# A change to a kernel

A Trainium2 kernel in raw Bass. Each change is traced through the code before it is run; then its result is given, and at the end why.

## The inputs

From the reference program:

~~~python
kernel_name = 'mk_flamingo_gated_d1_seqx_r4_2a80f2'
~~~

The reference program's inputs, by name, type and shape:

~~~text
x: float32 [4, 512, 512]
itok_BxS_13_99985: int32 [4, 512]
ctx_2048: float32 [4, 512, 512]
g_xattn: float32 [1]
g_ffn: float32 [1]
L0_ffn_gate_w: float32 [2048, 512]
L0_ffn_gate_b: float32 [2048]
L0_ffn_val_w: float32 [2048, 512]
L0_ffn_val_b: float32 [2048]
L0_ffn_out_w: float32 [512, 2048]
L0_ffn_out_b: float32 [512]
~~~

## The kernel

This version passes the check below. Parts that the changes do not touch are left out, as marked.

~~~python
import concourse.bass as bass
from concourse import mybir
from contextlib import ExitStack
def gated_block(nc, x, token_ids, ctx_w, g_xattn, g_ffn, gate_w, gate_b, val_w, val_b, out_w, out_b, out):
    f32, f16, bf16 = mybir.dt.float32, mybir.dt.float16, mybir.dt.bfloat16
    i32, u32 = mybir.dt.int32, mybir.dt.uint32
    ALU, ACT, AX = mybir.AluOpType, mybir.ActivationFunctionType, mybir.AxisListType
    P = 128
    B, S, D = x.shape
    N = B * S
    E = ctx_w.shape[0]
    KD = D // P
    H = gate_w.shape[1] // KD
    TILES = N // P
    UNITS = TILES + E - 1
    COLS = N // P
    PER_EXPERT = 25000 // E
    HC = H // D
    G = H // P
    EPS = 1e-5
    MAGIC = 12582912.0
    H_SCALE, W_SCALE, GU_SCALE = 64.0, 256.0, 4.0
    QMAX = 127.0
    CEIL = MAGIC * P
    OFF = 2 * N
    XG, XT, XS, YS = 6, 8, 3, 4
    MEAN, RSTD, TOKEN, ROW = D, D + 1, D + 2, D + 3
    XR = 11
    ZROW = H + 8
    EARLY = 8
    BOTH = range(EARLY, EARLY + E - 1)
    GAMMA_SLOT = (5, 10, 14)
    PAIRS = 3 * G // 2
    SUMMED = (0, 0, 2, 5, 8, 10, 13, 15, 16, 17, 18, 20, 22, 24, 24, 24, 24, 24, 24)
    ROUNDED = (0, 0, 0, 0, 0, 0, 2, 4, 6, 8, 8, 9, 10, 12, 14, 16, 20, 24, 24, 24, 24)
    SIGNED = (0, 0, 0, 0, 0, 0, 0, 1, 3, 5, 7, 8, 9, 10, 12, 14, 16, 17, 18)
    EARLY_SLOT = 15
    H_DMA = range(9, 17)
    WARM = 20
    HOT = (0, 8, COLS)
    COPIED = (1, 2, 4, 3, 5, 6)
    PIECES = E * KD // 2
    LOW_DVE = (E - 1) * KD // 2
    x_rows = x.rearrange("b s d -> (b s) d")
    out_rows = out.rearrange("b s d -> (b s) d")
    tok_v = token_ids.rearrange("b (q c) -> (b q) c", c=COLS)
    x1_low = nc.dram_tensor("x1_low", (EARLY * P, ROW), f32, kind="Internal").ap()
    x1_high = nc.dram_tensor("x1_high", (N - EARLY * P, ROW), f32, kind="Internal").ap()
    ctx = ExitStack()
    with ctx:
        def sb(name, shape, dt):
            return ctx.enter_context(nc.sbuf_tensor(name, shape, dt))
        def sem(name):
            return ctx.enter_context(nc.semaphore(name))
        raw = sb("raw", [P, 3 * G, D], f32)
        raw_flat = raw[:, :, :].rearrange("p g d -> p (g d)")
        tern = sb("tern", [P, 3 * G, D], bf16)
        w_both = sb("w_both", [P, E * KD * D], f32)
        w_hi, w_lo = (w_both[:, i * E * KD * D // 2:(i + 1) * E * KD * D // 2].bitcast(f16).rearrange("p (n d) -> p n d", d=D)
                      for i in range(2))
        xg = sb("xg", [P, XG, D], f32)
        h_sb = sb("h_sb", [P, D], f32)
        h16 = h_sb[:, :].bitcast(f16)
        h_next = tern[:, 2 * G + 12:2 * G + 14, :].rearrange("p g d -> p (g d)").bitcast(f32)
        def h_of(j):
            return h_next if isinstance(j, int) and j == H_DMA[-1] + 1 else h_sb[:, :]
        gu_sb = sb("gu_sb", [P, D], f32)
        turned = sb("turned", [P, 4, D], f16)
        hTs = [(turned[:, 0, :], turned[:, 1, :]), tuple(tern[:, 2 * G + i, :].bitcast(f16) for i in (4, 5))]
        hT_dma = tern[:, 2 * G + 6:2 * G + 10, :].bitcast(f16).rearrange("p (b i) d -> p b i d", b=2)
        guT_hi, guT_lo = turned[:, 2, :], turned[:, 3, :]
        x1_sb = sb("x1_sb", [P, XS, ROW], f32)
        ident32 = sb("ident32", [P, P], f32)
        ident16 = sb("ident16", [P, P], bf16)
# ... lines 75 to 123 left out
        def areas_of(region):
            at = 0
            def area(n, dt=f32):
                nonlocal at
                v = region[:, at:at + n]
                at += n
                assert at <= region.shape[1]
                return v if dt == f32 else v.bitcast(dt)
            return area
# ... lines 133 to 148 left out
        banks = ctx.enter_context(nc.psum_tensor("banks", [P, 8, D], f32))
        bank = [banks[:, i, :] for i in range(8)]
        hT_ps, a_ps, guT_ps, y_ps = bank[0:4]
# ... lines 152 to 155 left out
        def a_of(j):
            return bank[7] if isinstance(j, int) and j == 1 else a_ps
        first_hT = hT_ps[:, 0:D // 2], guT_ps[:, 0:D // 2]
        def hT_of(j):
            if isinstance(j, int) and j in H_DMA:
                return tuple(hT_dma[:, j % 2, i, :] for i in range(2))
            return hTs[isinstance(j, int) and j == 1]
# ... lines 163 to 166 left out
        def o_of(t):
            return {TILES - 3: bank[5], TILES - 2: bank[2]}.get(t, o_ps)
# ... lines 169 to 173 left out
        consts_made, consts32, consts16 = sem("consts_made"), sem("consts32"), sem("consts16")
# ... lines 175 to 180 left out
        unit_hot_made, units_named, silu_first = sem("unit_hot_made"), sem("units_named"), sem("silu_first")
        whi_made, wlo_made = sem("whi_made"), sem("wlo_made")
        tanh_made, yscale_made = sem("tanh_made"), sem("yscale_made")
        gathered = [sem(f"gathered{n}") for n in range(XG)]
        scattered = [sem(f"scattered{n}") for n in range(XS)]
        rstd_made = sem("rstd_made")
        unit_bn, unit_aggr, x1_bn, x1_stats, eps_added, tile_rstds = (
            sem("unit_bn"), sem("unit_aggr"), sem("x1_bn"), sem("x1_stats"), sem("eps_added"), sem("tile_rstds"))
        wlo_pool, w_scaled, w_copied = sem("wlo_pool"), sem("w_scaled"), sem("w_copied")
        h_turned, hTlo_half = sem("h_turned"), sem("hTlo_half")
        h_half, hT_half, hThi_half = sem("h_half"), sem("hT_half"), sem("hThi_half")
        h_made, hT_done, hThi_made, hTlo_made = sem("h_made"), sem("hT_done"), sem("hThi_made"), sem("hTlo_made")
        a_done, silu_made, gu_made = sem("a_done"), sem("silu_made"), sem("gu_made")
        guT_done, guThi_made, guTlo_made = sem("guT_done"), sem("guThi_made"), sem("guTlo_made")
        y_done, x1_made = sem("y_done"), sem("x1_made")
        abs_summed, gam_done, gam_step, gam_made = sem("abs_summed"), sem("gam_done"), sem("gam_step"), sem("gam_made")
        rounded, signed = sem("rounded"), sem("signed")
        bias_loaded = sem("bias_loaded")
        x1_loaded = [sem(f"x1_loaded{n}") for n in range(XT)]
# ... lines 200 to 203 left out
        zmax_made, z_step, zs_made, zq_made, zi_made, z_turned, z_read = (
            sem("zmax_made"), sem("z_step"), sem("zs_made"), *([sem(f"{name}{half}") for half in range(2)] for name in (
                "zq_made", "zi_made", "z_turned", "z_read")))
        xs2_made, zs2_made, outgam_made, bias_scaled = sem("xs2_made"), sem("zs2_made"), sem("outgam_made"), sem("bias_scaled")
        z_floor = sem("z_floor")
        z_turned_ps, z_turned_last = ([sem(f"{name}{half}") for half in range(2)] for name in ("z_turned_ps", "z_turned_last"))
        shift_step, shifts = sem("shift_step"), sem("shifts")
        o_done, o_made, biased, stored = sem("o_done"), sem("o_made"), sem("biased"), [sem(f"stored{n}") for n in range(YS)]
        o_last = sem("o_last")
        block = ctx.enter_context(nc.Block(no_gpsimd_drain=True))
        def flat(ap):
            return ap.rearrange("p a b -> p (a b)")
        @block.sync
        def _(sp):
            sp.dma_start(tok[:, :], tok_v).then_inc(tok_loaded, 16)
            def load_expert(e):
                sp.dma_start(flat(raw[:, 2 * G + KD * e:2 * G + KD * (e + 1), :]), ctx_w[e, :, :]).then_inc(ctx_loaded[e], 16)
            for e in range(E - 1):
                load_expert(e)
            sp.dma_start(gates[:, 0:1], g_xattn.partition_broadcast(P)).then_inc(gates_loaded, 16)
            sp.dma_start(gates[:, 1:2], g_ffn.partition_broadcast(P)).then_inc(gates_loaded, 16)
            sp.wait_ge(gathered[0], 16)
            load_expert(E - 1)
            def gathers_landed(j):
                sp.wait_ge(gathered[j % XG], 16 * (j // XG + 1))
            def turn_h(j):
                sp.wait_ge(hTlo_made, j + 1)
                if j >= H_DMA[0] + 2:
                    sp.wait_ge(a_done, j - 1)
                sp.dma_start_transpose(hT_dma[:, j % 2, :, :].rearrange("p i (k m) -> p (i k) m", m=P), h16).then_inc(h_turned, 16)
            def load_weights(n):
                m, q = n // 4, n % 4
                if n == 8:
                    sp.wait_ge(whi_made, PIECES)
                    sp.wait_ge(w_copied, LOW_DVE)
                    sp.wait_ge(wlo_pool, PIECES - LOW_DVE)
                w = (gate_w, val_w, out_w)[m]
                sp.dma_start(flat(raw[:, m * G + 4 * q:m * G + 4 * q + 4, :]), w[:, q * H:(q + 1) * H]).then_inc(raw_loaded[n], 16)
            def stored_units(count):
                for n in range(XS):
                    sp.wait_ge(scattered[n], 16 * ((count + XS - 1 - n) // XS))
            def load_rows(t):
                if t >= XR:
                    sp.wait_ge(stored[(t - XR) % YS], 16 * ((t - XR) // YS + 1))
                rows = x1_low[t * P:(t + 1) * P, :] if t < EARLY else x1_high[(t - EARLY) * P:(t - EARLY + 1) * P, :]
                sp.dma_start(x1_in[:, t % XR, :], rows).then_inc(x1_loaded[t % XT], 16)
            def turn_x(t):
                sp.wait_ge(xi_made, t + 1)
                if t >= 2:
                    sp.wait_ge(v_done, 2 * (t - 1))
                sp.dma_start_transpose(xiT[:, t % 2, :, :], xi).then_inc(x_turned, 16)
            def turn_z(t, half):
                sp.wait_ge(zi_made[half], t + 1)
                if t == 0:
                    sp.wait_ge(x1_made, UNITS)
                if t >= 2:
                    sp.wait_ge(z_read[half], t - 1)
                sp.dma_start_transpose(ziT[:, t % 2, half * G // 2:(half + 1) * G // 2, :],
                                       zi[:, half * H // 2:(half + 1) * H // 2]).then_inc(z_turned[half], 16)
# ... lines 263 to 274 left out
            stored_units(EARLY)
            sp.wait_ge(low_scattered, 16 * len(BOTH))
            load_rows(0)
            load_rows(1)
# ... lines 279 to 307 left out
        def _(pool):
            nc.gpsimd.memset(one[:, :], 1.0).then_inc(consts32, 1)
            for ap, pattern, first, step in ((iota_minus, [[-1, P]], 0, 0), (iota_id, [[1, COLS]], 1, COLS)):
                nc.gpsimd.iota(ap, pattern=pattern, base=first, channel_multiplier=step,
# ... lines 312 to 322 left out
            for ap, pattern, first, step in ((iota_unit, [[P, UNITS]], 0, 0), (iota_place, [[P, UNITS]], 0, 1)):
                nc.gpsimd.iota(ap, pattern=pattern, base=first, channel_multiplier=step,
                               allow_small_or_imprecise_dtypes=True).then_inc(consts32, 1)
            for ap, value in ((halves[:, 0, :], -0.5), (halves[:, 1, :], EPS),
                              (magic[:, 0:1], MAGIC), (magic[:, 1:2], -MAGIC), (ones32[:, :], 1.0)):
                nc.gpsimd.memset(ap, value).then_inc(consts32, 1)
            pool.wait_ge(consts32, 2)
            nc.gpsimd.tensor_scalar(iota_raised, iota_unit, CEIL, None, ALU.add).then_inc(units_raised, 1)
            pool.wait_ge(consts_made, 3)
            nc.gpsimd.tensor_copy(ident16[:, :], ident32[:, :]).then_inc(consts16, 1)
            def gather(j):
                if j >= XG:
                    pool.wait_ge(x1_made, j - XG + 1)
                nc.gpsimd.indirect_dma_start(
                    out=xg[:, j % XG, :], out_offset=None, in_=x_rows,
                    in_offset=bass.IndirectOffsetOnAxis(ap=gather_at[:, j:j + 1], axis=0)).then_inc(gathered[j % XG], 16)
            def scatter_to(j, rows, high, scattered_to):
                nc.gpsimd.indirect_dma_start(
                    out=rows, out_offset=bass.IndirectOffsetOnAxis(ap=scatter_at[:, high, j:j + 1], axis=0),
                    in_=x1_sb[:, j % XS, :], in_offset=None, bounds_check=rows.shape[0] - 1, oob_is_err=False,
                ).then_inc(scattered_to, 16)
# ... lines 344 to 356 left out
            def scatter_places():
                pool.wait_ge(places_read, 1)
                for k in range(1, E):
                    nc.gpsimd.tensor_tensor(place_of, place_of, shift[:, k - 1, :], ALU.subtract).then_inc(place_step, 1)
                    pool.wait_ge(place_step, k)
                nc.gpsimd.tensor_copy(scatter_at[:, 0, :], place_of).then_inc(scatter_ready, 1)
            eps_adds = [0]
            def rstd_of(var, to, eps, minus_half, eps_const, made):
                nc.gpsimd.tensor_tensor(eps, var, eps_const, ALU.add).then_inc(eps_added, 1)
                eps_adds[0] += 1
                pool.wait_ge(eps_added, eps_adds[0])
                nc.gpsimd.tensor_tensor(to, eps, minus_half, ALU.pow).then_inc(made, 1)
            def unit_rstd(j):
                pool.wait_ge(unit_aggr, j + 1)
                if j >= 2:
                    pool.wait_ge(h_made, j - 1)
                n = j % 2
                rstd_of(mean_var[:, n, 1:2], rstd[:, n:n + 1], var_eps[:, 0, n:n + 1], halves[:, 0, 0:1], halves[:, 1, 0:1], rstd_made)
            rstds = [0]
            def tile_rstd(t):
                pool.wait_ge(x1_loaded[t % XT], 16 * (t // XT + 1))
                of = x1_in[:, t % XR, RSTD:RSTD + 1]
                rstd_of(of, of, var_eps[:, 1, 0:1], halves[:, 0, 0:1], halves[:, 1, 0:1], tile_rstds)
                rstds[0] += 1
                pool.wait_ge(tile_rstds, rstds[0])
                mean = x1_in[:, t % XR, MEAN:MEAN + 1]
                nc.gpsimd.tensor_scalar(mean, mean, of, -1.0, ALU.mult, ALU.mult).then_inc(shifts, 1)
            def first_rstds(count):
                for t in range(count):
                    pool.wait_ge(x1_loaded[t % XT], 16 * (t // XT + 1))
                of, mean = x1_in[:, 0:count, RSTD], x1_in[:, 0:count, MEAN]
                rstd_of(of, of, var_eps[:, 1, 0:count], halves[:, 0, 0:count], halves[:, 1, 0:count], tile_rstds)
                rstds[0] += 1
                pool.wait_ge(tile_rstds, rstds[0])
                nc.gpsimd.tensor_tensor(mean, mean, of, ALU.mult).then_inc(shift_step, 1)
                pool.wait_ge(shift_step, 1)
                nc.gpsimd.tensor_scalar(mean, mean, one[:, 0:1], -1.0, ALU.mult, ALU.mult).then_inc(shifts, count)
            def w_low(p):
                pool.wait_ge(w_scaled, p - LOW_DVE + 1)
                nc.gpsimd.tensor_tensor(flat(w_lo[:, 2 * p:2 * p + 2, :]), flat(raw[:, 2 * G + 2 * p:2 * G + 2 * p + 2, :]),
                                        flat(w_hi[:, 2 * p:2 * p + 2, :]), ALU.subtract).then_inc(wlo_pool, 1)
            def name(j):
                if j >= XS:
                    pool.wait_ge(scattered[j % XS], 16 * (j // XS))
                if j - XS in BOTH:
                    pool.wait_ge(low_scattered, 16 * (j - XS - EARLY + 1))
                nc.gpsimd.tensor_copy(x1_sb[:, j % XS, TOKEN:ROW].bitcast(u32), gather_at[:, j:j + 1]).then_inc(named, 1)
            def round_pair(p):
                m = p // (G // 2)
                if p % (G // 2) == 0:
                    pool.wait_ge(gam_made, m + 1)
                    for q in range(4):
                        pool.wait_ge(raw_loaded[4 * m + q], 16)
                w = flat(raw[:, 2 * p:2 * p + 2, :])
                nc.gpsimd.tensor_scalar(w, w, inv_gam[:, m:m + 1], magic[:, 0:1], ALU.mult, ALU.add).then_inc(rounded, 1)
            def z_pair(t, c, width=2 * D):
                pool.wait_ge(s_made, 2 * t + c + 1)
                pool.wait_ge(v_made, 2 * t + c + 1)
                nc.gpsimd.tensor_tensor(z[:, t % 2, 2 * D * c:2 * D * c + width], g_sb[:, c, 0:width],
                                        v_sb[:, c, 0:width], ALU.mult).then_inc(z_made, 1)
            pool.wait_ge(consts32, 8)
            pool.wait_ge(gather_ready, 1)
            for j in range(3):
                gather(j)
            unit_rstd(0)
            gather(3)
            unit_rstd(1)
            unit_rstd(2)
            gather(4)
            scatter_places()
            for j in range(UNITS + 2):
                rounds = range(ROUNDED[j - 1], ROUNDED[j]) if j >= 1 else range(0)
                early_rounds = 1 if j < UNITS else 0
                for p in rounds[:early_rounds]:
# ... lines 431 to 452 left out
            def unshift_z(t):
                pool.wait_ge(zq_made[1], t + 1)
                if t >= 1:
                    pool.wait_ge(z_turned[1], 16 * t)
                nc.gpsimd.tensor_scalar(zi[:, H // 2:H], zq[:, H // 2:H], magic[:, 1:2], one[:, 0:1],
                                        ALU.add, ALU.mult).then_inc(zi_made[1], 1)
            def add_bias(t):
                pool.wait_ge(xn_made, t + 1)
                v = x1_in[:, t % XR, 0:D]
                nc.gpsimd.tensor_tensor(v, v, bias_o, ALU.add).then_inc(biased, 1)
            def store(t):
                pool.wait_ge(o_made, t + 2 if t == TILES - 1 else t + 1)
                if t >= YS:
                    pool.wait_ge(stored[t % YS], 16 * (t // YS))
                row_at = x1_in[:, t % XR, TOKEN:ROW].bitcast(u32)
                nc.gpsimd.indirect_dma_start(
                    out=out_rows, out_offset=bass.IndirectOffsetOnAxis(ap=row_at, axis=0),
                    in_=x1_in[:, t % XR, 0:D], in_offset=None).then_inc(stored[t % YS], 16)
# ... lines 471 to 492 left out
        def _(pe):
# ... lines 494 to 508 left out
            def keep_warm(count):
                for i in range(count):
                    nc.tensor.matmul(a_ps, w_hi[:, 0, 0:P], w_hi[:, 1, :], start=True, stop=True)
            pe.wait_ge(whi_made, 1)
            keep_warm(WARM)
            def turn_h(j):
                pe.wait_ge(h_made, j + 1)
                for k in range(KD):
                    last = nc.tensor.transpose(hT_ps[:, k * P:(k + 1) * P], h_of(j)[:, k * P:(k + 1) * P], ident32[:, :])
                last.then_inc(hT_done, 1)
            def expert_of(j):
                return pe.value_load(expert_row[0:1, bass.ds(j, 1)], min_val=0, max_val=(E - 1) * KD)
            def product(acc, hi, lo, e4, low_made, experts=None, between=None):
                if experts is not None:
                    pe.wait_ge(whi_made, experts * KD // 2)
# ... lines 524 to 526 left out
                for i, (a, w) in enumerate(passes):
# ... lines 528 to 533 left out
                    if a is lo:
                        pe.wait_ge(*low_made)
                    for k in range(KD):
                        if experts == 1 and i == 0 and k == KD // 2:
                            pe.wait_ge(hThi_made, 1)
                        last = nc.tensor.matmul(acc[:, :], a[:, k * P:(k + 1) * P], flat(w[:, bass.ds(e4 + k, 1), :]),
                                                start=(k == 0 and i == 0), stop=(k == KD - 1 and i == 2))
                return last
            def turn_gu(j):
                pe.wait_ge(gu_made, j + 1)
                for k in range(KD):
                    last = nc.tensor.transpose(guT_ps[:, k * P:(k + 1) * P], gu_sb[:, k * P:(k + 1) * P], ident32[:, :])
                last.then_inc(guT_done, 1)
            def sum_gamma(m):
                pe.wait_ge(abs_summed, G // 2 * (m + 1))
                pe.wait_ge(consts32, 8)
                if m:
                    pe.wait_ge(gam_made, m)
                of = slice(G // 2 * m, G // 2 * (m + 1))
                nc.tensor.matmul(gam_ps[:, of], ones32[:, :], abs_sum[:, of], start=True, stop=True).then_inc(gam_done, 1)
            def slot(j, before=True, unit=True, after=True, gamma=None, between=None):
                first = isinstance(j, int) and j == 1
                if before and not first:
                    turn_gu(j - 1)
                if unit:
                    e4 = expert_of(j)
                    if first:
                        pe.wait_ge(wlo_made, 3)
                    low_made = (hTlo_made, j + 1)
                    if isinstance(j, int) and j in H_DMA:
                        low_made = (h_turned, 16 * (j - H_DMA[0] + 1))
                        pe.wait_ge(*low_made)
                    elif isinstance(j, int) and j == 0:
                        pe.wait_ge(hThi_half, 1)
                    else:
                        pe.wait_ge(hThi_made, j + 1)
                    product(a_of(j), *hT_of(j), e4, low_made,
                            j + 1 if isinstance(j, int) and j < E else None, between).then_inc(a_done, 1)
                if gamma is not None:
                    sum_gamma(gamma)
# ... lines 574 to 591 left out
            def turn_second():
                pe.wait_ge(hTlo_half, 1)
                pe.wait_ge(hTlo_made, 1)
                turn_h(1)
# ... lines 596 to 603 left out
            def gate(t, n, c, pair, start=False):
                if not start:
                    pe.wait_ge(v_made, n - 1)
                for b in range(2):
                    for k in range(KD):
                        last = nc.tensor.matmul(ring[pair][:, b, :], flat(xiT[:, bass.ds(t % 2, 1), k, :]),
                                                tern[:, k * HC + 2 * c + b, :], start=(k == 0), stop=(k == KD - 1))
                last.then_inc(g_done, 1)
            def val(t, n, c, pair, start=False):
                if not start:
                    pe.wait_ge(g_made, n)
                for b in range(2):
                    for k in range(KD):
                        last = nc.tensor.matmul(ring[pair][:, b, :], flat(xiT[:, bass.ds(t % 2, 1), k, :]),
                                                tern[:, G + k * HC + 2 * c + b, :], start=(k == 0), stop=(k == KD - 1))
                last.then_inc(v_done, 1)
            def down(t, half, start=False, to=o_ps):
                pe.wait_ge(z_turned[half], 16 * (t + 1))
                if half == 0 and to is o_ps:
                    if start:
                        pe.wait_ge(signed, PAIRS)
                    else:
                        pe.wait_ge(o_made, t)
                for k in range(half * G // 2, (half + 1) * G // 2):
                    last = nc.tensor.matmul(to, flat(ziT[:, bass.ds(t % 2, 1), k, :]), tern[:, 2 * G + k, :],
                                            start=(k == 0), stop=(k == G - 1))
                last.then_inc(z_read[half], 1)
            def turn_last(half):
                pe.wait_ge(v_made, 2 * TILES)
                pe.wait_ge(zi_made[half], TILES)
                for k in range(G // 2):
                    at = (half * G // 2 + k) * P
                    last = nc.tensor.transpose(zT_last[half][:, k * P:(k + 1) * P], zi_last[:, at:at + P], ident16[:, :])
                last.then_inc(z_turned_ps[half], 1)
            def last_down(c):
                t, n = TILES - 1, 0
                for half in (1, 0):
                    pe.wait_ge(z_turned_last[half], 1)
                    for k in range(half * G // 2, (half + 1) * G // 2):
                        last = nc.tensor.matmul(o_halves[c], flat(ziT[:, bass.ds(t % 2, 1), k, :]),
                                                tern[:, 2 * G + k, c * D // 2:(c + 1) * D // 2], start=(n == 0), stop=(n == G - 1))
                        n += 1
                last.then_inc(o_last, 1)
            def ffn_slot(t, third, downs=True, start_down=False):
                pe.wait_ge(x_turned, 16 * (t + 1))
                gate(t, 2 * t, 0, third)
                val(t, 2 * t, 0, (third + 1) % 3)
                if downs:
                    down(t - 3, 0, start_down)
                gate(t, 2 * t + 1, 1, (third + 2) % 3)
                val(t, 2 * t + 1, 1, third)
                if downs:
                    down(t - 3, 1)
# ... lines 657 to 694 left out
        def _(act):
            act.wait_ge(consts32, 1)
            nc.scalar.activation(tanh_g[:, 0:1], one[:, :], ACT.Silu).then_inc(silu_first, 1)
            act.wait_ge(rows_counted, 2)
            nc.scalar.activation(ids, iota_id.unsqueeze(2).broadcast_to([P, COLS, UNITS]), ACT.Copy).then_inc(tables_made, 1)
            nc.scalar.activation(minus_rows, iota_minus.unsqueeze(2).broadcast_to([P, P, COLS]), ACT.Copy).then_inc(tables_made, 1)
            def w_high(p):
                if p % 2 == 0:
                    act.wait_ge(ctx_loaded[p // 2], 16)
                nc.scalar.activation(flat(w_hi[:, 2 * p:2 * p + 2, :]), flat(raw[:, 2 * G + 2 * p:2 * G + 2 * p + 2, :]),
                                     ACT.Copy, scale=W_SCALE).then_inc(whi_made, 1)
            def w_copy(p):
                if p == 2:
                    act.wait_ge(places_read, 1)
                elif p == 5:
                    act.wait_ge(gu_made, 2)
                elif p == 3 or p == 4:
                    act.wait_ge(wlo_made, 1 if p == 3 else 4)
                nc.scalar.activation(flat(w_pair[p]), flat(raw[:, 2 * G + 2 * p:2 * G + 2 * p + 2, :]),
                                     ACT.Copy, scale=W_SCALE).then_inc(w_copied, 1)
            def w_scale(p):
                act.wait_ge(whi_made, p + 1)
                w = flat(raw[:, 2 * G + 2 * p:2 * G + 2 * p + 2, :])
                nc.scalar.activation(w, w, ACT.Copy, scale=W_SCALE).then_inc(w_scaled, 1)
            w_high(0)
            w_high(1)
            w_copy(0)
            w_copy(1)
            w_high(2)
            w_high(3)
            w_high(4)
            w_high(5)
            w_copy(3)
            w_copy(2)
            def h_hi(j):
                if j in H_DMA:
                    act.wait_ge(h_made, j + 1)
                    if j == H_DMA[0]:
                        act.wait_ge(hT_done, j)
                    else:
                        act.wait_ge(h_turned, 16 * (j - H_DMA[0]))
                    nc.scalar.activation(h16[:, 0:D], hT_ps[:, :], ACT.Copy, scale=H_SCALE).then_inc(hThi_made, 1)
                    return
                if j == 0:
                    for half, done, made in ((0, hT_half, hThi_half), (1, hT_done, hThi_made)):
                        act.wait_ge(done, 1)
                        nc.scalar.activation(hT_of(0)[0][:, half * D // 2:(half + 1) * D // 2], first_hT[half], ACT.Copy,
                                             scale=H_SCALE).then_inc(made, 1)
                    return
                act.wait_ge(hT_done, j + 1 if j < H_DMA[0] else j + 1 - len(H_DMA))
                nc.scalar.activation(hT_of(j)[0], hT_ps[:, :], ACT.Copy, scale=H_SCALE).then_inc(hThi_made, 1)
            def silu(j):
                act.wait_ge(a_done, j + 1)
                nc.scalar.activation(gu_sb[:, :], a_of(j)[:, :], ACT.Silu, scale=1 / (H_SCALE * W_SCALE)).then_inc(silu_made, 1)
            def gu_hi(j):
                act.wait_ge(guT_done, j + 1)
                nc.scalar.activation(guT_hi, guT_ps[:, :], ACT.Copy, scale=GU_SCALE).then_inc(guThi_made, 1)
            def sum_abs(p):
                act.wait_ge(raw_loaded[p // 2], 16)
                if p:
                    act.wait_ge(abs_summed, p)
                if p == G:
                    act.wait_ge(high_ready, 1)
                to = 2 * p if p < G else 2 * G + 12
                nc.scalar.activation(flat(tern[:, to:to + 2, :]), flat(raw[:, 2 * p:2 * p + 2, :]), ACT.Abs,
                                     accum_out=abs_sum[:, p:p + 1]).then_inc(abs_summed, 1)
            def sign_pair(p):
                act.wait_ge(rounded, p + 1)
                nc.scalar.activation(flat(tern[:, bass.ds(2 * p, 2), :]), flat(raw[:, bass.ds(2 * p, 2), :]), ACT.Sign,
                                     bias=magic[:, 1:2]).then_inc(signed, 1)
# ... lines 765 to 768 left out
            def slot(j):
# ... lines 770 to 772 left out
                if j >= 1:
                    gu_hi(j - 1)
                for p in sums[:j > 1]:
                    sum_abs(p)
                for p in signs[:first_sign]:
                    sign_pair(p)
                if j == 0:
                    h_hi(1)
                    w_high(6)
                silu(j)
                if 0 < j < UNITS - 1 and j + 1 not in H_DMA:
                    h_hi(j + 1)
                if j + 2 in H_DMA:
                    h_hi(j + 2)
                if j == 0:
                    w_scale(6)
                    w_copy(4)
                if j == 1:
                    w_high(7)
                    w_copy(5)
                    w_scale(7)
                for p in sums[j > 1:]:
                    sum_abs(p)
                if j >= EARLY_SLOT + 2:
                    x_round(j - EARLY_SLOT - 2)
                    x_unshift(j - EARLY_SLOT - 2)
                if j >= EARLY_SLOT + 1:
                    norm(j - EARLY_SLOT - 1)
                for p in signs[first_sign:]:
                    sign_pair(p)
            def x_round(t):
                act.wait_ge(xs_made, t + 1)
                if not (isinstance(t, int) and t == 0):
                    act.wait_ge(xi_made, t)
                nc.scalar.activation(xq, xn, ACT.Identity, scale=flat(sc[:, bass.ds(t, 1), 2:3]),
                                     bias=magic[:, 0:1]).then_inc(xq_made, 1)
                nc.scalar.activation(flat(sc[:, bass.ds(t, 1), 3:5]), gam[:, 0:2], ACT.Copy,
                                     scale=flat(sc[:, bass.ds(t, 1), 1:2])).then_inc(xs2_made, 1)
            def x_unshift(t):
                act.wait_ge(xq_made, t + 1)
                if not (isinstance(t, int) and t == 0):
                    act.wait_ge(x_turned, 16 * t)
                nc.scalar.activation(xi, xq, ACT.Identity, bias=magic[:, 1:2]).then_inc(xi_made, 1)
            def z_round(t, half, start=False):
                act.wait_ge(zs_made, t + 1)
                if not start:
                    act.wait_ge(zi_made[half], t)
                a, b = half * H // 2, (half + 1) * H // 2
                nc.scalar.activation(zq[:, a:b], flat(z[:, bass.ds(t % 2, 1), a:b]), ACT.Identity,
                                     scale=flat(sc[:, bass.ds(t, 1), 12:13]), bias=magic[:, 0:1]).then_inc(zq_made[half], 1)
            def out_scale(t):
                act.wait_ge(zs_made, t + 1)
                nc.scalar.activation(flat(sc[:, bass.ds(t, 1), 13:14]), flat(sc[:, bass.ds(t, 1), 11:12]), ACT.Copy,
                                     scale=out_gam[:, 0:1]).then_inc(zs2_made, 1)
            def norm(t):
                act.wait_ge(shifts, t + 1)
                if not (isinstance(t, int) and t == 0):
                    act.wait_ge(xq_made, t)
                of = flat(x1_in[:, bass.ds(t % XR, 1), :])
                nc.scalar.activation(xn, of[:, 0:D], ACT.Identity, scale=of[:, RSTD:RSTD + 1],
                                     bias=of[:, MEAN:MEAN + 1]).then_inc(xn_made, 1)
            def unshift_z(t, start=False):
                act.wait_ge(zq_made[0], t + 1)
                if not start:
                    act.wait_ge(z_turned[0], 16 * t)
                nc.scalar.activation(zi[:, 0:H // 2], zq[:, 0:H // 2], ACT.Identity, bias=magic[:, 1:2]).then_inc(zi_made[0], 1)
            def silu_gate(t, c):
                act.wait_ge(g_made, 2 * t + c + 1)
                nc.scalar.activation(g_sb[:, c, :], g_sb[:, c, :], ACT.Silu).then_inc(s_made, 1)
# ... lines 842 to 893 left out
            act.wait_ge(z_read[0], TILES - 2)
            nc.scalar.activation(flat(ziT[:, (TILES - 1) % 2, 0:G // 2, :]), zT_last[0], ACT.Copy).then_inc(z_turned_last[0], 1)
        @block.vector
        def _(dve):
            steps = [0]
            def then(ins):
                steps[0] += 1
                ins.then_inc(route_step, 1)
                dve.wait_ge(route_step, steps[0])
# ... lines 903 to 921 left out
            v.scalar_tensor_tensor(minus_row, unit_a, -CEIL, slot_f, ALU.add, ALU.subtract).then_inc(rows_named, 1)
            dve.wait_ge(consts32, 8)
            dve.wait_ge(units_raised, 1)
            v.tensor_tensor(unit_hot[:, :, :], iota_raised.unsqueeze(1).broadcast_to([P, COLS, UNITS]),
# ... lines 926 to 941 left out
            def w_low(p):
                dve.wait_ge(whi_made, p + 1)
                dve.wait_ge(w_copied, COPIED[p])
                v.scalar_tensor_tensor(flat(w_lo[:, 2 * p:2 * p + 2, :]), flat(w_pair[p]), 1.0,
                                       flat(w_hi[:, 2 * p:2 * p + 2, :]), ALU.mult, ALU.subtract).then_inc(wlo_made, 1)
            def unit_rows(j):
                return flat(xg[:, bass.ds(j % XG, 1), :])
            def norm(j):
                dve.wait_ge(rstd_made, j + 1)
                n = j % 2
                if j in H_DMA:
                    dve.wait_ge(hTlo_made, j)
                elif j == H_DMA[-1] + 1:
                    dve.wait_ge(abs_summed, PAIRS)
                elif j == H_DMA[-1] + 2:
                    dve.wait_ge(h_turned, 16 * len(H_DMA))
                if j == 0:
                    for a, made in ((0, h_half), (D // 2, h_made)):
                        v.tensor_scalar(h_of(0)[:, a:a + D // 2], unit_rows(0)[:, a:a + D // 2], mean_var[:, n, 0:1], rstd[:, n:n + 1],
                                        ALU.subtract, ALU.mult).then_inc(made, 1)
                    return
                v.tensor_scalar(hT_ps[:, :] if j in H_DMA else h_of(j), unit_rows(j), mean_var[:, n, 0:1], rstd[:, n:n + 1],
                                ALU.subtract, ALU.mult).then_inc(h_made, 1)
            def unit_stats(j):
                dve.wait_ge(gathered[j % XG], j // XG * 16 + 16)
                if j:
                    dve.wait_ge(unit_aggr, j)
                v.bn_stats(bn6[:, 0, :], unit_rows(j)).then_inc(unit_bn, 1)
                dve.wait_ge(unit_bn, j + 1)
                if j >= 2:
                    dve.wait_ge(h_made, j - 1)
                v.bn_aggr(mean_var[:, j % 2, :], bn6[:, 0, :]).then_inc(unit_aggr, 1)
            def h_low(j):
                if j == 0:
                    for half, hi_made, made in ((0, hThi_half, hTlo_half), (1, hThi_made, hTlo_made)):
                        dve.wait_ge(hi_made, 1)
                        hi, lo = (of[:, half * D // 2:(half + 1) * D // 2] for of in hT_of(0))
                        v.scalar_tensor_tensor(lo, first_hT[half], H_SCALE, hi, ALU.mult, ALU.subtract).then_inc(made, 1)
                    return
                dve.wait_ge(hThi_made, j + 1)
                hi, lo = (h16[:, 0:D], h16[:, D:2 * D]) if j in H_DMA else hT_of(j)
                v.scalar_tensor_tensor(lo, hT_ps[:, :], H_SCALE, hi, ALU.mult, ALU.subtract).then_inc(hTlo_made, 1)
            def gu(j):
                dve.wait_ge(silu_made, j + 1)
                v.scalar_tensor_tensor(gu_sb[:, :], a_of(j)[:, :], 1 / (H_SCALE * W_SCALE), gu_sb[:, :],
                                       ALU.mult, ALU.mult).then_inc(gu_made, 1)
            def gu_low(j):
                dve.wait_ge(guThi_made, j + 1)
                v.scalar_tensor_tensor(guT_lo, guT_ps[:, :], GU_SCALE, guT_hi, ALU.mult, ALU.subtract).then_inc(guTlo_made, 1)
            def x1(j):
                dve.wait_ge(y_done, j + 1)
                if j >= XS:
                    dve.wait_ge(scattered[j % XS], 16 * (j // XS))
                if j - XS in BOTH:
                    dve.wait_ge(low_scattered, 16 * (j - XS - EARLY + 1))
                v.scalar_tensor_tensor(x1_sb[:, j % XS, 0:D], y_ps[:, :], y_scale[:, 0:1], xg[:, j % XG, :],
                                       ALU.mult, ALU.add).then_inc(x1_made, 1)
            def x1_bn_stats(j):
                dve.wait_ge(x1_made, j + 1)
                v.bn_stats(bn6[:, 1, :], x1_sb[:, j % XS, 0:D]).then_inc(x1_bn, 1)
            def x1_aggr(j):
                dve.wait_ge(x1_bn, j + 1)
                v.bn_aggr(x1_sb[:, j % XS, MEAN:MEAN + 2], bn6[:, 1, :]).then_inc(x1_stats, 1)
            def gamma(m):
                dve.wait_ge(gam_done, m + 1)
                v.tensor_reduce(gam_sum[:, m:m + 1], gam_ps[:, G // 2 * m:G // 2 * (m + 1)], AX.X, ALU.add).then_inc(gam_step, 1)
                dve.wait_ge(gam_step, 2 * m + 1)
                v.tensor_scalar(gam[:, m:m + 1], gam_sum[:, m:m + 1], 1 / (H * D), 1e-5, ALU.mult, ALU.max).then_inc(gam_step, 1)
                dve.wait_ge(gam_step, 2 * m + 2)
                v.reciprocal(inv_gam[:, m:m + 1], gam[:, m:m + 1]).then_inc(gam_made, 1)
            def padding_before():
                then(v.tensor_tensor(padding[:, 0:E - 1], base[:, 1:E], prefix_ps[:, COLS * E:(COLS + 1) * E - 1], ALU.subtract))
                then(v.tensor_tensor(padding[:, 0:E - 1], padding[:, 0:E - 1], base[:, 0:E - 1], ALU.subtract))
                for k in range(1, E):
                    v.tensor_scalar(shift[:, k - 1, :], iota_unit, base[:, k:k + 1], padding[:, k - 1:k], ALU.is_ge, ALU.mult)
                then(v.tensor_scalar(absent, perm_ps, 0.5, float(OFF), ALU.is_lt, ALU.mult))
                v.tensor_tensor(place_of, iota_place, absent, ALU.add).then_inc(places_read, 1)
            def high_places():
                dve.wait_ge(place_step, E - 1)
                then(v.tensor_scalar(absent, place_of, float(EARLY * P), float(OFF), ALU.is_lt, ALU.mult))
                v.scalar_tensor_tensor(scatter_at[:, 1, :], place_of, -float(EARLY * P), absent,
                                       ALU.add, ALU.add).then_inc(high_ready, 1)
            w_low(0)
            w_low(1)
            unit_stats(0)
            padding_before()
            norm(0)
            unit_stats(1)
            h_low(0)
            norm(1)
            w_low(2)
            unit_stats(2)
            h_low(1)
            w_low(3)
            dve.wait_ge(tanh_made, 1)
            v.tensor_scalar(y_scale[:, :], tanh_g[:, 0:1], 1 / (GU_SCALE * W_SCALE), None, ALU.mult).then_inc(yscale_made, 1)
            dve.wait_ge(yscale_made, 1)
            def col(t, k):
                return sc[:, t, k:k + 1]
            def x_max(t):
                dve.wait_ge(xn_made, t + 1)
                v.tensor_reduce(col(t, 0), xn, AX.X, ALU.max, apply_absolute_value=True).then_inc(x_step, 1)
            def x_gamma(t):
                dve.wait_ge(x_step, 2 * t + 1)
                v.tensor_scalar(col(t, 1), col(t, 0), 1e-5, 1 / QMAX, ALU.max, ALU.mult).then_inc(x_step, 1)
            def x_scales(t):
                dve.wait_ge(x_step, 2 * t + 2)
                v.reciprocal(col(t, 2), col(t, 1)).then_inc(xs_made, 1)
            def pre_gate(t, c):
                n = 2 * t + c
                if c == 0:
                    dve.wait_ge(xs2_made, t + 1)
                dve.wait_ge(g_done, n + 1)
                if n >= 2:
                    dve.wait_ge(z_made, n - 1)
                v.scalar_tensor_tensor(g_sb[:, c, :], flat(ring[(4 * t + 2 * c + 1) % 3 if t else 0]), col(t, 3), bias_g[:, 2 * c * D:2 * (c + 1) * D],
                                       ALU.mult, ALU.add).then_inc(g_made, 1)
            def pre_val(t, c):
                n = 2 * t + c
                dve.wait_ge(v_done, n + 1)
                if n >= 2:
                    dve.wait_ge(z_made, n - 1)
                v.scalar_tensor_tensor(v_sb[:, c, :], flat(ring[(4 * t + 2 * c + 2) % 3 if t else 1]), col(t, 4), bias_v[:, 2 * c * D:2 * (c + 1) * D],
                                       ALU.mult, ALU.add).then_inc(v_made, 1)
            def z_max(t, c):
                dve.wait_ge(z_made, 2 * t + c + 1)
                if t == 0 and c == 1:
                    dve.wait_ge(z_floor, 1)
                v.tensor_reduce(col(t, 5 + c), z[:, t % 2, 2 * D * c:2 * D * (c + 1) + c], AX.X, ALU.max,
                                apply_absolute_value=True).then_inc(zmax_made, 1)
            def z_max_both(t):
                dve.wait_ge(zmax_made, 2 * t + 2)
                v.tensor_scalar(col(t, 11), col(t, 5), col(t, 6), 1 / QMAX, ALU.max, ALU.mult).then_inc(z_step, 1)
            def z_scales(t):
                dve.wait_ge(z_step, t + 1)
                v.reciprocal(col(t, 12), col(t, 11)).then_inc(zs_made, 1)
            def finish(t):
                dve.wait_ge(z_read[1], t + 1)
                dve.wait_ge(biased, t + 1)
                dve.wait_ge(zs2_made, t + 1)
                if t == 0:
                    dve.wait_ge(x1_made, UNITS)
                v.scalar_tensor_tensor(x1_in[:, t % XR, 0:D], o_of(t), col(t, 13), x1_in[:, t % XR, 0:D],
                                       ALU.mult, ALU.add).then_inc(o_made, 1)
# ... lines 1086 to 1139 left out
            for t in range(TILES):
# ... lines 1141 to 1147 left out
                if 2 <= t < TILES - 2:
                    x_max(t + 2)
                if t >= 1:
                    z_scales(t - 1)
                if 2 <= t < TILES - 2:
                    x_gamma(t + 2)
                pre_gate(t, 1)
                if t == 3:
                    finish(0)
                if 2 <= t < TILES - 2:
                    x_scales(t + 2)
                if 1 <= t < TILES - 1:
                    z_max(t, 0)
                pre_val(t, 1)
                if t == 0:
                    x_max(3)
                    z_max(t, 0)
                    x_gamma(3)
                    x_scales(3)
                if 3 < t < TILES - 1:
                    finish(t - 3)
            t, last = TILES - 1, slice(D, 2 * D)
            dve.wait_ge(s_made, 2 * TILES)
            dve.wait_ge(v_made, 2 * TILES)
            v.tensor_tensor(z[:, t % 2, H - D:H], g_sb[:, 1, last], v_sb[:, 1, last], ALU.mult).then_inc(z_last, 1)
            z_max(t, 0)
            dve.wait_ge(z_last, 1)
            z_max(t, 1)
            z_max_both(t)
            z_scales(t)
# ... lines 1178 to 1196 left out
_INS = ["x", "itok_BxS_13_99985", "ctx_2048", "g_xattn", "g_ffn", "L0_ffn_gate_w", "L0_ffn_gate_b",
        "L0_ffn_val_w", "L0_ffn_val_b", "L0_ffn_out_w", "L0_ffn_out_b"]
def kernel(**inputs):
# ... lines 1200 to 1204 left out
    for name in _INS:
# ... lines 1206 to 1209 left out
        elif name in ("L0_ffn_gate_w", "L0_ffn_val_w", "L0_ffn_out_w"):
# ... lines 1211 to 1213 left out
        args.append(nc.dram_tensor(f"in_{name}", a.shape, mybir.dt.from_np(a.dtype), kind="ExternalInput").ap())
    out = nc.dram_tensor("out_0", inputs["x"].shape, mybir.dt.float32, kind="ExternalOutput").ap()
# ... lines 1216 to 1218 left out
~~~

## The check

Each version is built for the chip and then run in the instruction-level simulator with its race detector on. The run must end, and the outputs must be finite and agree with the reference within bounds. A version can fail by a data race, a semaphore race, a deadlock, NaN or inf, wrong values, a read of memory that it has not written, or a refusal by the build. The simulator fills memory that was never written with NaN and refuses most reads of bytes that still belong to an earlier tile.

## Change 1, to the kernel above

~~~diff
--- before.py
+++ after.py
@@ -36,7 +36,7 @@
     SIGNED = (0, 0, 0, 0, 0, 0, 0, 1, 3, 5, 7, 8, 9, 10, 12, 14, 16, 17, 18)
     EARLY_SLOT = 15
     H_DMA = range(9, 17)
-    WARM = 20
+    WARM = 30
     HOT = (0, 8, COLS)
     COPIED = (1, 2, 4, 3, 5, 6)
     PIECES = E * KD // 2
@@ -60,8 +60,10 @@
                       for i in range(2))
         xg = sb("xg", [P, XG, D], f32)
         h_sb = sb("h_sb", [P, D], f32)
-        h16 = h_sb[:, :].bitcast(f16)
+        h16 = tern[:, 2 * G + 14:2 * G + 16, :].rearrange("p g d -> p (g d)").bitcast(f16), h_sb[:, :].bitcast(f16)
         h_next = tern[:, 2 * G + 12:2 * G + 14, :].rearrange("p g d -> p (g d)").bitcast(f32)
+        def h16_of(j):
+            return h16[(j - H_DMA[0]) % 2]
         def h_of(j):
             return h_next if isinstance(j, int) and j == H_DMA[-1] + 1 else h_sb[:, :]
         gu_sb = sb("gu_sb", [P, D], f32)
@@ -230,7 +232,7 @@
                 sp.wait_ge(hTlo_made, j + 1)
                 if j >= H_DMA[0] + 2:
                     sp.wait_ge(a_done, j - 1)
-                sp.dma_start_transpose(hT_dma[:, j % 2, :, :].rearrange("p i (k m) -> p (i k) m", m=P), h16).then_inc(h_turned, 16)
+                sp.dma_start_transpose(hT_dma[:, j % 2, :, :].rearrange("p i (k m) -> p (i k) m", m=P), h16_of(j)).then_inc(h_turned, 16)
             def load_weights(n):
                 m, q = n // 4, n % 4
                 if n == 8:
@@ -329,6 +331,7 @@
             pool.wait_ge(consts32, 2)
             nc.gpsimd.tensor_scalar(iota_raised, iota_unit, CEIL, None, ALU.add).then_inc(units_raised, 1)
             pool.wait_ge(consts_made, 3)
+            pool.wait_ge(consts32, 8)
             nc.gpsimd.tensor_copy(ident16[:, :], ident32[:, :]).then_inc(consts16, 1)
             def gather(j):
                 if j >= XG:
@@ -414,7 +417,6 @@
                 pool.wait_ge(v_made, 2 * t + c + 1)
                 nc.gpsimd.tensor_tensor(z[:, t % 2, 2 * D * c:2 * D * c + width], g_sb[:, c, 0:width],
                                         v_sb[:, c, 0:width], ALU.mult).then_inc(z_made, 1)
-            pool.wait_ge(consts32, 8)
             pool.wait_ge(gather_ready, 1)
             for j in range(3):
                 gather(j)
@@ -729,11 +731,11 @@
             def h_hi(j):
                 if j in H_DMA:
                     act.wait_ge(h_made, j + 1)
-                    if j == H_DMA[0]:
-                        act.wait_ge(hT_done, j)
-                    else:
-                        act.wait_ge(h_turned, 16 * (j - H_DMA[0]))
-                    nc.scalar.activation(h16[:, 0:D], hT_ps[:, :], ACT.Copy, scale=H_SCALE).then_inc(hThi_made, 1)
+                    if j == H_DMA[0] + 1:
+                        act.wait_ge(hT_done, H_DMA[0])
+                    elif j > H_DMA[0] + 1:
+                        act.wait_ge(h_turned, 16 * (j - H_DMA[0] - 1))
+                    nc.scalar.activation(h16_of(j)[:, 0:D], hT_ps[:, :], ACT.Copy, scale=H_SCALE).then_inc(hThi_made, 1)
                     return
                 if j == 0:
                     for half, done, made in ((0, hT_half, hThi_half), (1, hT_done, hThi_made)):
@@ -782,6 +784,11 @@
                 silu(j)
                 if 0 < j < UNITS - 1 and j + 1 not in H_DMA:
                     h_hi(j + 1)
+                late_sums = sums[j > 1:]
+                if j + 2 == H_DMA[0]:
+                    for p in late_sums:
+                        sum_abs(p)
+                    late_sums = ()
                 if j + 2 in H_DMA:
                     h_hi(j + 2)
                 if j == 0:
@@ -791,7 +798,7 @@
                     w_high(7)
                     w_copy(5)
                     w_scale(7)
-                for p in sums[j > 1:]:
+                for p in late_sums:
                     sum_abs(p)
                 if j >= EARLY_SLOT + 2:
                     x_round(j - EARLY_SLOT - 2)
@@ -979,7 +986,7 @@
                         v.scalar_tensor_tensor(lo, first_hT[half], H_SCALE, hi, ALU.mult, ALU.subtract).then_inc(made, 1)
                     return
                 dve.wait_ge(hThi_made, j + 1)
-                hi, lo = (h16[:, 0:D], h16[:, D:2 * D]) if j in H_DMA else hT_of(j)
+                hi, lo = (h16_of(j)[:, 0:D], h16_of(j)[:, D:2 * D]) if j in H_DMA else hT_of(j)
                 v.scalar_tensor_tensor(lo, hT_ps[:, :], H_SCALE, hi, ALU.mult, ALU.subtract).then_inc(hTlo_made, 1)
             def gu(j):
                 dve.wait_ge(silu_made, j + 1)
@@ -1021,10 +1028,10 @@
                 then(v.tensor_scalar(absent, place_of, float(EARLY * P), float(OFF), ALU.is_lt, ALU.mult))
                 v.scalar_tensor_tensor(scatter_at[:, 1, :], place_of, -float(EARLY * P), absent,
                                        ALU.add, ALU.add).then_inc(high_ready, 1)
+            padding_before()
             w_low(0)
             w_low(1)
             unit_stats(0)
-            padding_before()
             norm(0)
             unit_stats(1)
             h_low(0)
@@ -1154,14 +1161,14 @@
                 pre_gate(t, 1)
                 if t == 3:
                     finish(0)
+                pre_val(t, 1)
                 if 2 <= t < TILES - 2:
                     x_scales(t + 2)
-                if 1 <= t < TILES - 1:
-                    z_max(t, 0)
-                pre_val(t, 1)
                 if t == 0:
                     x_max(3)
+                if t < TILES - 1:
                     z_max(t, 0)
+                if t == 0:
                     x_gamma(3)
                     x_scales(3)
                 if 3 < t < TILES - 1:
~~~

### Trace

1. Hunks in order.
- `WARM` 20 to 30: more dummy matmuls into `a_ps`.
- `h16` becomes a pair: `tern` rows 2G+14 to 2G+15, and `h_sb`. `h16_of(j)` alternates from j=9.
- SP `turn_h` transposes from `h16_of(j)`.
- Pool's `wait_ge(consts32, 8)` moves ahead of the `ident16` copy.
- ACT `h_hi` gets new waits: none beyond `h_made` at j=9, `hT_done` at j=10, `h_turned` 16*(j-10) from j=11.
- ACT slot 7 does its late sums before `h_hi(9)`.
- DVE `h_low` uses `h16_of(j)`.
- `padding_before()` moves ahead of `w_low(0)`.
- FFN loop: `x_scales` and `z_max(t, 0)` move behind `pre_val(t, 1)`.

2. Sizes. `COPIED` has six entries and LOW_DVE = (E-1)*KD//2. A 2 KiB bank of D floats gives D=512 and KD=4, so E=4. PAIRS=24 matches the last entry of `SUMMED` and gives G=16. `ROUNDED` has 21 entries, read at j up to UNITS+1, so UNITS=19 and TILES=16. `tern` has 48 rows. The new buffer is rows 46 and 47: 1024 bf16, seen as 1024 f16. `h_low` and `h_hi` each write 512, both to SBUF with 2-byte elements, and the transpose takes 2-byte data. Shapes and dtypes fit, and no space is added.

3. Who else uses rows 46 and 47? `hTs[1]` is rows 36 and 37, `hT_dma` 38 to 41, `h_next` 44 and 45. `sum_abs` writes 0 to 31 for p<16, then 44 and 45. `sign_pair(23)` writes 46 and 47; `SIGNED` ends at 18 after slot 18, so pair 23 follows. By then ACT has passed `silu(15)`, whose `a_done` follows PE's wait for transpose 15, the last reader of this buffer. The printed lines close that end. Areas carved by `areas_of` and `w_pair` are left out, so an earlier tenant cannot be judged.

4. Does `h_hi(9)` need its dropped `hT_done` wait? It writes rows 46 and 47, no longer `h_sb`. It reads `hT_ps`, written by `norm(9)`, whose increment brings `h_made` to 10. `norm(9)` waits `hTlo_made` 9, so `h_low(8)` has finished reading the bank, after `hThi_made` 9 and the PE transposes. No bank conflict arises.
`h_hi(10)` writes `h_sb`; `hT_done` at 9 means PE has finished transposes 0 to 8 out of it. That also closes.

5. Reuse of buffers. `h_hi(11)` reuses rows 46 and 47 and waits `h_turned` 16, meant as transpose 9. `h_hi(12)` reuses `h_sb` and waits 32, meant as 9 and 10. The totals are as intended if each transpose ends before the next begins. Is that still so?

6. Before the change, `h_hi(10)` waited `h_turned` 16. Transpose 10 waits `hTlo_made` 11, which follows `h_low(10)`, which follows `h_hi(10)`; so transpose 9 had landed before 10 was issued. The same held for each later pair.
Now `h_hi(10)` waits `h_made` 11 and `hT_done` 9. `norm(10)` waits `hTlo_made` 10, that is `h_low(9)`. `h_low(10)` waits `hThi_made` 11. SP's `turn_h(10)` waits `hTlo_made` 11; its j>=11 branch is not taken. None of these waits for transpose 9. ACT's `h_hi(10)` is in slot 8, behind `silu(8)`, which needs only `a_done` 9, hence unit 8, a unit without DMA transpose.
So transpose 10 may be issued with 9 still in flight, both adding 16 to `h_turned`.

7. Could the left-out slot order on DVE restore it? Only something like `gu(9)` ahead of `h_low(10)` would, since `a_done` 10 follows the PE wait for `h_turned` 16. That order is unseen. Try the next pair: `turn_h(11)` waits `hTlo_made` 12 and `a_done` 10. `h_hi(11)` waits `h_turned` 16. Both give transpose 9 only; transpose 10 is not among them. So in the steady state transposes j and j+1 overlap by design of the two buffers.

8. Which waits are exposed? PE `low_made = (h_turned, 16 * (j - H_DMA[0] + 1))`: 16 for unit 9, 32 for unit 10. ACT `h_hi(11)` also waits 16. With 9 and 10 in flight, some of the first 16 can come from transpose 10. The Trainium skill's DMA page warns of exactly this: engines finish separately, and two DMAs in flight on one semaphore let a threshold pass before the first has fully landed; the same queue does not order completions. Both transposes come from SP, so the two-stream corruption rule is not what applies. The fault is the shared count. Elsewhere overlapping loads get one semaphore each (`x1_loaded[t % XT]`, `raw_loaded[n]`); `x_turned` stays serial because `x_unshift` waits 16*t. `h_turned` has lost that property.

9. Remaining places. Pool `consts32` 8: `one`, two unit iotas and five memsets make 8, all issued by Pool earlier, so the moved wait ends.
`WARM`: PE alone writes `a_ps` there, and 30 trips add no access.
`padding_before()` earlier: it needs `prefix_ps`, `perm_ps` and `iota_place`; the wait on the PE results lies in left-out lines. The transitive wait lost is `gathered[0]` in `unit_stats(0)`, plus the two `w_low` waits. `w_copy(2)` still waits `places_read`. No printed conflict.

10. Slot 7 sums: `sum_abs` there waits for loads and its own count. None visibly needs `h_hi(9)`, so no cycle shows.

11. FFN reordering. `z_max(t, 0)` still runs once for t=0 to 14, with t=15 after the loop. At t=0 the order `x_max(3)`, `z_max`, `x_gamma`, `x_scales` stays. At t=5, `pre_val(5,1)` has n=11 and waits `z_made` 10, pairs up to (4,1), which need no `z_max(5,0)`. The pair (5,0) needs `v_made` 11, already issued. `x_scales(7)` later delays only `x_round(7)`. This closes.

12. Weighing. The semaphore fault follows from the printed waits: the serialising `h_turned` wait went one transpose back while PE and ACT still count on one semaphore. It comes before any wrong data in `hT_dma`, which would be a consequence. The doubt is a hidden ordering on SP or DVE, or a checker that takes transposes of one queue as completing in order. The forecast is a semaphore race on `h_turned`.

Verdict before the run: it fails with a semaphore race (chance of passing: 34 in 100).

### Result

The version failed with a semaphore race.

~~~text
SemaphoreRace: PE (I-6755) waits for semaphore $164 h_turned >= 16, which can be met by SP (I-84) (incremented it to 16) and also by SP (I-87) (incremented it to 32): on hardware the wait may pass after either.
~~~

## Trying a fix

Steps 6 to 8 found this. `PE (I-6755)` is the unit 9 wait for `h_turned >= 16`; `SP (I-84)` and `SP (I-87)` are then transposes 9 and 10. The repair must land each transpose before SP issues the next. A wait in `turn_h` covers PE, ACT and DVE at once.

~~~diff
--- before.py
+++ after.py
@@ -231,4 +231,6 @@
             def turn_h(j):
                 sp.wait_ge(hTlo_made, j + 1)
+                if j > H_DMA[0]:
+                    sp.wait_ge(h_turned, 16 * (j - H_DMA[0]))
                 if j >= H_DMA[0] + 2:
                     sp.wait_ge(a_done, j - 1)
~~~

Transpose j now starts only after 16 * (j - 9) increments, all from earlier transposes, so every increment that a consumer's wait does not count is ordered after those it counts. SP waits only for its own issued transfers, so no cycle arises. Both `h16` buffers stay, and ACT and DVE may still prepare the next unit during a transpose. No space or semaphore is added. The remaining risk is a second fault that this one hid, such as an earlier tenant of `tern` rows 46 and 47 or the moved `padding_before()`. Chance of passing: 77 in 100.

The patched version passed the check.

The run confirms that one wait in `turn_h` removes the race and that no second fault stops this version, which was not run on a chip. The patch cures the fault but adds more order than needed: it gives up the overlap of consecutive transposes and holds back SP's later work. The fix's "must land each transpose before SP issues the next" is too strong: one semaphore per `h16` buffer, with every target recounted, would also keep the counts apart.

## Why change 1 failed

The deciding rule is on the Trainium skill's DMA page: a DMA's engines finish separately, so two DMAs in flight on one semaphore let a threshold pass before the first has fully landed. Before the change, `act.wait_ge(h_turned, 16 * (j - H_DMA[0]))` ahead of the next `h_hi` kept `h_turned` to one transpose in flight.

By that page a chip could be harmed: PE could read stale parts of `hT_dma`. Not run.

The trace in hindsight. The forecast of the verdict was right. Steps 6 and 8 decided it: 6 shows the lost ordering of transposes 9 and 10, 8 the exposed PE wait for 16.

One false generality, step 8: "Elsewhere overlapping loads get one semaphore each". Two gate loads both increment `gates_loaded`, with no wait between them. The verdict does not rest on it.

Step 7 left open an unseen DVE order that might put `gu(9)` before `h_low(10)`; the result settles that nothing ordered the pair. Step 9 on `padding_before()` and step 3 on earlier tenants of rows 46 and 47 rested on left-out lines. The patched version passes with both still in place.

To carry over. When a second buffer lets consecutive DMAs overlap, check whether a relaxed wait was also what kept their shared semaphore to one DMA in flight; if so, look for a waiter whose target counts only the earlier DMA. The later DMA's increments are safe for it when they are ordered after that wait or after the increments it counts, and a waiter that counts both DMAs in full is safe too. Where neither holds, give each slot its own semaphore, with every waiter's target recounted and each reuse of a slot still ordered, or make the issuing engine wait for the earlier DMA, which gives up the overlap.
